# A change to a kernel

A Trainium2 kernel in raw Bass. Each change is traced through the code before it is run; then its result is given, and at the end why.

## The inputs

From the reference program:

~~~python
kernel_name = 'mk_xattn_ffn_d2_seqx_r8_266f6f'
~~~

The reference program's inputs, by name, type and shape:

~~~text
x: float32 [16, 56, 512]
ctx_4096: float32 [16, 1500, 512]
L0_xattn_conv_w: float32 [1, 2, 7]
L0_xattn_bn_gamma: float32 [1]
L0_xattn_bn_beta: float32 [1]
L0_ffn_router_w: float32 [512, 16]
L0_ffn_router_b: float32 [16]
L0_ffn_router_bias: float32 [16]
L0_ffn_ew1: float32 [16, 512, 128]
L0_ffn_eb1: float32 [16, 128]
L0_ffn_ew2: float32 [16, 512, 128]
L0_ffn_eb2: float32 [16, 128]
L0_ffn_ew3: float32 [16, 128, 512]
L0_ffn_eb3: float32 [16, 512]
L0_ffn_sw1: float32 [512, 256]
L0_ffn_sb1: float32 [256]
L0_ffn_sw2: float32 [512, 256]
L0_ffn_sb2: float32 [256]
L0_ffn_sw3: float32 [256, 512]
L0_ffn_sb3: float32 [512]
L1_xattn_Wq: float32 [512, 512]
L1_xattn_bq: float32 [512]
L1_xattn_Wk: float32 [512, 512]
L1_xattn_bk: float32 [512]
L1_ffn_W_base: float32 [512, 512]
L1_ffn_b_base: float32 [512]
L1_ffn_W_gate: float32 [8, 512]
L1_ffn_W_thr: float32 [512]
L1_ffn_b_thr: float32 [1]
L1_ffn_A_w: float32 [8, 16, 512]
L1_ffn_B_w: float32 [8, 512, 16]
~~~

## The kernel

This version passes the check below. Parts that the changes do not touch are left out, as marked.

~~~python
from contextlib import ExitStack
import concourse.bass as bass
from concourse import mybir
F32 = mybir.dt.float32
I32 = mybir.dt.int32
U32 = mybir.dt.uint32
BF16 = mybir.dt.bfloat16
ALU = mybir.AluOpType
ACT = mybir.ActivationFunctionType
AX = mybir.AxisListType
P = 128
BIG = 3.4028235e38
EPS = 1e-5
class Chain:
    def __init__(self, eng, sem, base=0):
        self.eng, self.sem, self.base, self.n = eng, sem, base, 0
    def step(self, ins):
        self.n += 1
        return ins.then_inc(self.sem, 1)
    def settle(self, upto=None):
        self.eng.wait_ge(self.sem, self.base + (self.n if upto is None else upto))
# ... lines 22 to 24 left out
def bass_xattn_ffn_layers(nc, A, out):
    x_dram, ctx_dram = A["x"], A["ctx_4096"]
    B, C, D = x_dram.shape
    S = ctx_dram.shape[1]
    KD = D // P
    E, INTER = A["L0_ffn_ew1"].shape[0], A["L0_ffn_ew1"].shape[2]
    SP = 125
    SPLIT = 112
    SJ = S // SP
    SG = SJ // 4
# ... lines 35 to 41 left out
    T = B // 2
# ... lines 43 to 51 left out
    GR = 4
# ... lines 53 to 55 left out
    with ctx:
        def sb(name, shape, dt=F32):
            return ctx.enter_context(nc.sbuf_tensor(name, shape, dt))
        def sem(name):
            return ctx.enter_context(nc.semaphore(name))
# ... lines 61 to 63 left out
        xnat = sb("xnat", [P, T, D])
# ... lines 65 to 72 left out
        wq = work[:, 0:2048].rearrange("p (k n) -> p k n", k=KD)
# ... lines 74 to 92 left out
        turned = [(work[:, PIECE * n:PIECE * (n + 1)] if n < 6 else hsh[:, PIECE * (n - 6):PIECE * (n - 5)])
                  .rearrange("p (j y i) -> p j y i", j=SJ, y=2) for n in range(8)]
# ... lines 95 to 100 left out
        got = [slots[:, 2 * SJ * D + D * n:2 * SJ * D + D * (n + 1)] for n in range(2 * T)]
# ... lines 102 to 105 left out
        probs = spare[:, 1024:1024 + SJ * P].rearrange("p (j n) -> p j n", j=SJ)
        probsT = spare[:, 2560:2560 + SJ * P].rearrange("p (j n) -> p j n", j=SJ)
# ... lines 108 to 112 left out
        SPAD = SJ * P
# ... lines 114 to 133 left out
        pathmean = sb("pathmean", [P, P])
        ones = sb("ones", [P, P])
        lower = sb("lower", [P, GR * GR + T * E])
        reset = sb("reset", [P, KD * C])
# ... lines 138 to 158 left out
        cw_bc = sb("cw_bc", [P, 16])
# ... lines 160 to 186 left out
        place, second_gate = (a[:, :, :].rearrange("p k c -> p (k c)")[:, 0:T * E].rearrange("p (t e) -> p t e", t=T) for a in (f1, f2))
# ... lines 188 to 191 left out
        STEPS = KD * SG
        late = slots[:, SJ * D:]
        slot = [a.rearrange("p (j d) -> p j d", j=SJ) for a in [slots[:, 0:SJ * D]] + [late[:, s * SJ * D:(s + 1) * SJ * D] for s in range(3)]]
        ctxT = [late[:, SJ * D + s * KD * S:SJ * D + (s + 1) * KD * S].rearrange("p (k s) -> p k s", k=KD) for s in range(2)]
# ... lines 196 to 199 left out
        names = """bf_ready ident_loaded edge_ready past_done fb_finished conv_loaded conv_bands gated b12_loaded rows_loaded sums_done partial_ready counts_done cmp_done dve_s pool_sel
            sel_ready flag_ready fb_tp_done fb_evac dve_fb dve_red pool_cr pool_over full_ready fsum_done
            fb_done wait_over act_over zeroed bias_loaded x_loaded const_loaded w_loaded tp_done tp_evac
            xn_stored ew_loaded sh_loaded picked_ready ranks_done slots_ready x_rows_done x_rows_ready y_rows_ready blocks_ready copy12_ready copy3_ready tx_done
            xbT_ready hb_done hb_summed hb_silu hb_ready hbT_done hbT_ready yb_done yb_ready combined
            ctxT_free ln_var ln_root ln_ready lnT_done lnT_evac pre_done pre_evac conv_in bn_a bn_b bn_c
            sig_in sig_out delta_ready delta_done delta_added router_done gates_ready gateT_done
            gateT_evac y_added h_done silu_done hT_ready y_done dve_ln dve_conv dve_rt dve_at dve_fin
            pool_bias experts_done o_half q_done q_evac qr_ready qbk_done qbk_ready block_turned
            s_done neg_bias exp_done pt_done pt_evac o_done o_added gl_done gl_copied exp9 w_ready hw_ready
            hwT_done hwT_evac fin_done fin_added stored last_var last_root last_ready last_turned last_xT_evac pre_dve pre_cc logits_exp stats_done dve_qb""".split()
        s = {n: sem(n) for n in names}
        ctx_loaded = [sem(f"ctx_loaded{n}") for n in range(2)]
        cslot_loaded = [sem(f"cslot_loaded{n}") for n in range(4)]
        first_loaded = [sem(f"first_loaded{n}") for n in range(SG)]
        fb_loaded = [sem(f"fb_loaded{n}") for n in range(2)]
        xb_loaded = [sem(f"xb_loaded{n}") for n in range(4)]
        yb_stored = [sem(f"yb_stored{n}") for n in range(4)]
        gathered = [sem(f"gathered{n}") for n in range(T)]
        block = ctx.enter_context(nc.Block())
        @block.sync
        def _(sp):
            sp.dma_start(ident[:, :], A["ident"]).then_inc(s["ident_loaded"], 16)
# ... lines 223 to 249 stand in the diff
                for c in range(KD):
                    weights(bw[:, c, :].rearrange("p (e r) -> p e r", e=E1),
                            A["L1_ffn_B_w"][:, c * P:(c + 1) * P, :].rearrange("e p r -> p e r"))
            def small_weights():
                weights(rw[:, :, :], A["L0_ffn_router_w"].rearrange("(k p) n -> p k n", p=P))
                weights(eb3[0:E, :], A["L0_ffn_eb3"])
                weights(eb3[E:E + 1, :], row(A["L0_ffn_sb3"]))
                weights(route[:, :], A["route"])
                weights(rb_bc[:, 0, :], row(A["L0_ffn_router_b"]).broadcast_to([P, E]))
                weights(rb_bc[:, 1, :], row(A["L0_ffn_router_bias"]).broadcast_to([P, E]))
                weights(bthr_bc[:, :], row(A["L1_ffn_b_thr"]).broadcast_to([P, 1]))
            def load(dst, src):
                sp.dma_start(dst, src).then_inc(s["rows_loaded"], 16)
            def row_weights():
                load(rows12[0:4, :], A["L1_ffn_W_thr"].rearrange("(k p) -> k p", p=P))
                load(rows12[4:8, :], A["L1_xattn_bk"].rearrange("(k p) -> k p", p=P))
                load(rows12[8:12, :], A["L1_xattn_bq"].rearrange("(k p) -> k p", p=P))
                load(gaterows, A["L1_ffn_W_gate"])
                for m in range(2):
                    load(b12rows[1:ES - 1, m, :], A[f"L0_ffn_eb{m + 1}"])
                    for h in range(2):
# ... lines 271 to 278 stand in the diff
                      8: lora_b, 9: small_weights, 10: row_weights}
            for b in range(2, B):
                next_ctx(b, b % 2)
                if b in beside:
                    beside[b]()
# ... lines 284 to 294 stand in the diff
                for m in range(2):
                    sp.dma_start(w12[:, :, m], A[f"L0_ffn_ew{m + 1}"][e].rearrange("(k p) n -> p k n", p=P)).then_inc(s["ew_loaded"], 16)
                sp.dma_start(ew[:, e, 1024:1536], A["L0_ffn_ew3"][e]).then_inc(s["ew_loaded"], 16)
            sp.wait_ge(s["pre_evac"], PRE_ACT - 2)
            for m in range(2):
                sp.dma_start(sw12[:, :, m * 256:(m + 1) * 256],
                             A[f"L0_ffn_sw{m + 1}"].rearrange("(k p) n -> p k n", p=P)).then_inc(s["sh_loaded"], 16)
            sp.dma_start(sw3, A["L0_ffn_sw3"].rearrange("(h p) n -> p h n", p=P)).then_inc(s["sh_loaded"], 16)
            for m in range(2):
                sp.dma_start(b12_bc[:, :, m * INTER:(m + 1) * INTER],
                             A[f"L0_ffn_eb{m + 1}"].unsqueeze(0).broadcast_to([P, E, INTER])).then_inc(s["b12_loaded"], 16)
            for t in range(T):
                sp.wait_ge(s["ln_ready"], T + t + 1)
                sp.dma_start(xn[t * P:(t + 1) * P, :], normed[:, t, :]).then_inc(s["xn_stored"], 16)
            for n in range(NB):
                sp.wait_ge(s["yb_ready"], n + 1)
                sp.dma_start(ys[n * P:(n + 1) * P, :], yb[n % 4]).then_inc(yb_stored[n % 4], 16)
# ... lines 312 to 320 stand in the diff
                if n == 2:
                    sp.wait_ge(s["combined"], T)
                for h in range(2):
                    cslot_load(n, n, h)
            with sp.Fori(0, T // 2 - 1) as i:
                for p in range(2):
                    for h in range(2):
                        sp.wait_ge(s[("o_half", "o_done")[h]], 2 * i + p + 1 + 2 * h)
                        for a in range(2):
                            cslot_load(4 * i + 2 * p + a + 4, 2 * p + a, h)
            for t in range(T):
                sp.wait_ge(s["fin_added"], t + 1)
                for j in range(2):
                    sp.dma_start(out[2 * t + j], xnat[R * j:R * j + C, t, :]).then_inc(s["stored"], 16)
# ... lines 335 to 344 stand in the diff
            pool.wait_ge(s["zeroed"], 5)
            def split(b, p):
                pool.wait_ge(s["sel_ready"], b + 1)
                pool.sem_inc(s["pool_over"], 1)
                cols = bass.ds(b * R, C)
                pool.tensor_tensor(crucial[:, :, cols], sel[p][:, :, :], xnT[:, :, cols], ALU.mult).then_inc(s["pool_cr"], 1)
                pool.wait_ge(s["pool_cr"], b + 1)
                pool.sem_inc(s["pool_over"], 1)
                pool.tensor_tensor(xnT[:, :, cols], xnT[:, :, cols], crucial[:, :, cols], ALU.subtract).then_inc(s["pool_sel"], 1)
# ... lines 354 to 369 left out
            def base_bias(t):
                pool.wait_ge(s["last_ready"], t + 1)
                rows = xnat[:, bass.ds(t, 1), :]
# ... lines 373 to 379 left out
        def _(act):
            act.sem_inc(s["tp_evac"], 4)
            def ln_root(stage):
                act.wait_ge(s["ln_var"], stage + 1)
                act.activation(lns[:, :], lnv[:, :], ACT.Sqrt).then_inc(s["ln_root"], 1)
            def ln_evac(stage, tiles=range(T)):
                for t in tiles:
                    act.wait_ge(s["lnT_done"], stage * T + t + 1)
                    act.activation(xnT[:, :, t * P:(t + 1) * P],
                                   bank[4 + t % 4].rearrange("p (k n) -> p k n", k=KD), ACT.Copy).then_inc(s["lnT_evac"], 1)
            def evac(b, p, m, order=ORDER):
                g = order[m]
                act.wait_ge(s["tp_done"], b * KD * SG + m + 1)
                act.activation(ctxT[p][:, g // SG, (g % SG) * GW:(g % SG + 1) * GW],
                               bank[m % 4][:, 0:GW], ACT.Copy).then_inc(s["tp_evac"], 1)
            def partial_copy(b, hp):
                act.wait_ge(s["sums_done"], b * HALVES + hp + 1)
                act.activation(partial[hp % 2], bank[4 + hp % 2][:, 0:2 * P], ACT.Copy).then_inc(s["partial_ready"], 1)
            def past(b, p, k):
                if k == 0:
                    act.wait_ge(s["edge_ready"], b + 1)
                    act.wait_ge(s["tp_evac"], (b + 1) * KD * SG + 4)
# ... lines 402 to 405 left out
            def search(b, p, last=False):
                for hp in range(HALVES):
                    if not last:
                        if hp == 0:
                            act.wait_ge(s["cmp_done"], b * 2 * HALVES)
                            act.wait_ge(s["sel_ready"], b)
                        evac(b + 1, 1 - p, 2 * hp)
                    partial_copy(b, hp)
                    if not last:
# ... lines 415 to 431 stand in the diff
            search(B - 1, 1, last=True)
            act.wait_ge(s["flag_ready"], 1)
            with act.If(act.value_load(flag[0:1, 0:1], min_val=0, max_val=1) > 0):
                act.sem_inc(s["fb_evac"], 4)
                with act.Fori(0, T) as i:
                    for p in range(2):
                        act.wait_ge(s["ctxT_free"], 2 * i + p + 1)
                        for g in range(KD * SG):
                            act.wait_ge(s["fb_tp_done"], (2 * i + p) * KD * SG + g + 1)
                            act.activation(ctxT[p][:, g // SG, (g % SG) * GW:(g % SG + 1) * GW],
# ... lines 442 to 444 left out
            def pre(dst, src):
                act.activation(dst, src, ACT.Copy).then_inc(s["pre_evac"], 1)
# ... lines 447 to 488 left out
            for h in range(2):
                mine = slice(4 * h, 4 * h + 4)
                act.wait_ge(s["ln_var"], 2 + h)
                act.activation(lns[:, mine], lnv[:, mine], ACT.Sqrt).then_inc(s["ln_root"], 1)
                ln_evac(1, range(4 * h, 4 * h + 4))
# ... lines 494 to 532 left out
            def pair_root(g):
                act.wait_ge(s["ln_var"], 3 + g + 1)
                act.activation(lns[:, 2 * g:2 * g + 2], lnv[:, 2 * g:2 * g + 2], ACT.Sqrt).then_inc(s["ln_root"], 1)
            def pair_xT(g):
                for t in (2 * g, 2 * g + 1):
                    act.wait_ge(s["lnT_done"], 2 * T + t + 1)
                    act.activation(xnT[:, :, t * P:(t + 1) * P], bank[1 + t % 2].rearrange("p (k n) -> p k n", k=KD),
                                   ACT.Copy).then_inc(s["lnT_evac"], 1)
# ... lines 541 to 575 left out
            def attention(pair, g, p, last=False, first=False):
                if not first:
# ... lines 578 to 582 left out
                act.activation(probs[:, :, (QD - 1) * QR:SP], PS4[:, QD - 1, 0:SJ * LAST].rearrange("p (j i) -> p j i", j=SJ), ACT.Exp,
                               bias=am[:, 2:3], scale=SCALE, accum_out=am[:, 7:8]).then_inc(s["exp_done"], 1)
                act.activation(probs[:, :, 0:(QD - 1) * QR].rearrange("p j (r i) -> p r j i", r=QD - 1),
                               PS4[:, 0:QD - 1, 0:SJ * QR].rearrange("p r (j i) -> p r j i", j=SJ), ACT.Exp,
                               bias=am[:, 2:3], scale=SCALE, accum_out=am[:, 3:4]).then_inc(s["exp_done"], 1)
                for g3 in range(SG):
                    act.wait_ge(s["pt_done"], pair * SG + g3 + 1)
                    act.activation(probsT[0:SP, 4 * g3:4 * g3 + 4, :], bank[PT_BANK[g3]][0:SP, :].rearrange("p (j n) -> p j n", j=4),
                                   ACT.Copy).then_inc(s["pt_evac"], 1)
                if not last:
# ... lines 593 to 597 left out
            attention(0, bass.ds(0, 1), 1, first=True)
# ... lines 599 to 603 left out
            attention(T - 1, None, None, last=True)
# ... lines 605 to 607 left out
        def _(pe):
            pe.sem_inc(s["o_done"], 2)
            pe.sem_inc(s["s_done"], 4)
            def mm(o, l, r, first, last):
                return pe.matmul(o, l, r, start=first, stop=last)
            def ln_turn(stage, beside=None):
                for t in range(T):
                    pe.wait_ge(s["ln_ready"], stage * T + t + 1)
                    if t >= 4:
                        pe.wait_ge(s["lnT_evac"], stage * T + t - 3)
                    for k in range(KD):
                        ins = pe.transpose(bank[4 + t % 4][:, k * P:(k + 1) * P], normed[:, t, k * P:(k + 1) * P], ident[:, :])
                    ins.then_inc(s["lnT_done"], 1)
                    if beside:
                        beside(t)
            pe.wait_ge(s["ident_loaded"], 16)
            def turn_ctx(b, p, m, order=ORDER):
                g = order[m]
                pe.wait_ge(s["tp_evac"], b * KD * SG + m + 1)
                for q in range(4):
                    ins = pe.transpose(bank[m % 4][:, q * SP:(q + 1) * SP],
                                       slot[p][0:SP, 4 * (g % SG) + q, (g // SG) * P:(g // SG + 1) * P], ident[0:SP, 0:SP])
                ins.then_inc(s["tp_done"], 1)
            def half_sum(b, hp, j):
                h = hp % 2
                pe.wait_ge(s["cmp_done"], b * 2 * HALVES + hp * 2 + j + 1)
                for q in range(SJ):
                    ins = pe.matmul(bank[4 + h][:, j * P:(j + 1) * P], above[2 * h + j][:, q * P:(q + 1) * P],
                                    identb[:, :], start=q == 0, stop=q == SJ - 1)
                if j == 1:
                    ins.then_inc(s["sums_done"], 1)
            def half_counts(b, hp):
                h = hp % 2
                pe.wait_ge(s["partial_ready"], b * HALVES + hp + 1)
                for j in range(2):
                    ins = pe.matmul(bank[6 + h][:, j:j + 1], partial[h][:, j * P:(j + 1) * P], onesb[:, 0:1],
                                    start=True, stop=True)
                ins.then_inc(s["counts_done"], 1)
            def search(b, p, nxt=None, last=False):
                for hp in range(HALVES):
# ... lines 648 to 654 stand in the diff
                        turn_ctx(b + 1, 1 - p, 2 * hp + 1)
                    half_counts(b, hp)
            def first_search():
                for hp in range(HALVES):
# ... lines 659 to 676 stand in the diff
            search(B - 1, 1, last=True)
            pe.wait_ge(s["full_ready"], 1)
            mm(bank[4][0:1, 0:1], ones[:, 0:1], fsum[:, :], True, True).then_inc(s["fsum_done"], 1)
            pe.wait_ge(s["flag_ready"], 1)
# ... lines 681 to 687 stand in the diff
                                ins = pe.transpose(bank[g % 4][:, q * SP:(q + 1) * SP],
                                                   slot[p][0:SP, 4 * (g % SG) + q, (g // SG) * P:(g // SG + 1) * P], ident[0:SP, 0:SP])
                            ins.then_inc(s["fb_tp_done"], 1)
# ... lines 691 to 722 left out
            def j_mq(x):
                def build(b):
                    for k in range(KD):
                        ins = mm(b, wq[:, k, x * P:(x + 1) * P], wk[:, k, :], k == 0, k == KD - 1)
                    return ins
                return build
            def j_uv_rows(b):
                for k in range(KD):
                    for m, (w, at) in enumerate(((wq, 4), (wk, 8))):
# ... lines 732 to 762 left out
            mm(bank[1][:, 0:2], pathmean[:, :], bnmv[:, 0:2, 0], True, True).then_inc(s["bn_a"], 1)
            pe.wait_ge(s["bn_b"], 2)
            mm(bank[1][:, 2:4], pathmean[:, :], sm[:, 0:2], True, True).then_inc(s["bn_a"], 1)
# ... lines 766 to 779 left out
            assert job.total == PRE_ACT
            def router(t):
                pe.wait_ge(s["lnT_evac"], T + t + 1)
# ... lines 783 to 785 left out
            ln_turn(1, lambda t: router(t - 2) if t >= 2 else None)
# ... lines 787 to 808 left out
            pe.wait_ge(s["lnT_evac"], 2 * T)
# ... lines 810 to 875 left out
            pe.sem_inc(s["experts_done"], 1)
# ... lines 877 to 888 left out
            def pair_turn(g):
                for t in (2 * g, 2 * g + 1):
                    pe.wait_ge(s["ln_ready"], 2 * T + t + 1)
                    if t >= 2:
                        pe.wait_ge(s["lnT_evac"], 2 * T + t - 1)
# ... lines 894 to 896 left out
            def pair_q(g):
                pe.wait_ge(s["lnT_evac"], 2 * T + 2 * g + 2)
# ... lines 899 to 917 left out
            def score(pair, m):
# ... lines 919 to 921 left out
                for y in range(2):
                    for a in range(2):
                        rows = slice(R * a, R * a + R)
                        for r in range(QD):
                            lanes = slice(QR * r, QR * (r + 1))
                            n = QR if r < QD - 1 else LAST
                            ins = mm(bank[r][rows, 0:SJ * n], qr[lanes, 2 * (m % 2) + y, m // 2, rows],
# ... lines 929 to 952 left out
            def attention(pair, p, first=False):
                for m in range(CH):
                    score(pair, m)
                    if not first:
# ... lines 957 to 960 left out
                if not first:
# ... lines 962 to 964 left out
                for g in range(SG):
                    if g == SG - 1 and not first:
                        pe.wait_ge(s["fin_added"], pair)
                    for q in range(4):
                        ins = pe.transpose(bank[PT_BANK[g]][0:SP, q * P:(q + 1) * P], probs[:, 4 * g + q, 0:SP], ident[:, :])
                    ins.then_inc(s["pt_done"], 1)
                pe.wait_ge(s["o_added"], pair + 1)
                for j in range(SJ):
                    if j % 4 == 0:
                        pe.wait_ge(s["pt_evac"], pair * SG + j // 4 + 1)
                    for a in range(2):
                        rows = slice(R * a, R * a + R)
                        ins = mm(bank[7][rows, :], probsT[0:SP, j, rows], slot[2 * p + a][0:SP, j, :], j == 0, j == SJ - 1)
                    if j == SJ // 2 - 1:
                        ins.then_inc(s["o_half"], 1)
                ins.then_inc(s["o_done"], 1)
            pe.sem_inc(s["o_added"], 1)
            attention(0, 0, first=True)
# ... lines 983 to 991 left out
        def _(dve):
            ln = Chain(dve, s["dve_ln"])
            def layernorm(stage, stats=True):
                if stats:
                    for t in range(T):
                        ln.step(dve.bn_stats(bnst[:, t, :], xnat[:, t, :]))
                    ln.settle()
                for t in range(T):
                    ln.step(dve.bn_aggr(bnmv[:, t, :], bnst[:, t, :]))
                ln.settle()
                dve.tensor_scalar(lnv[:, :], bnmv[:, :, 1], EPS, None, ALU.add).then_inc(s["ln_var"], 1)
                dve.wait_ge(s["ln_root"], stage + 1)
                ln.link(dve.reciprocal(lnr[:, :], lns[:, :]))
                for t in range(T):
                    dve.tensor_scalar(normed[:, t, :], xnat[:, t, :], bnmv[:, t, 0:1], lnr[:, t:t + 1],
                                      ALU.subtract, ALU.mult).then_inc(s["ln_ready"], 1)
            dve.sem_inc(s["ctxT_free"], 2)
            dve.wait_ge(s["ident_loaded"], 16)
            ini = Chain(dve, s["pre_dve"])
            dve.tensor_copy(identb[:, :], ident[:, :]).then_inc(s["bf_ready"], 1)
            dve.memset(onesb[:, :], 1.0).then_inc(s["bf_ready"], 1)
            for k in range(KD):
# ... lines 1014 to 1020 stand in the diff
                rows = band[:, ch, 29:]
                ini.link(dve.tensor_scalar(rows, shifted[:, 0:P + 6], cw_bc[:, 7 * ch:7 * ch + 1], None, ALU.mult))
                for n in range(1, 7):
                    ini.link(dve.scalar_tensor_tensor(out=rows, in0=shifted[:, n:n + P + 6], scalar=cw_bc[:, 7 * ch + n:7 * ch + n + 1],
                                                      in1=rows, op0=ALU.mult, op1=ALU.add))
            dve.sem_inc(s["conv_bands"], 1)
            def bc(ap, n):
                return ap.unsqueeze(2).broadcast_to([P, KD, n])
            def over_wait():
                dve.sem_inc(s["wait_over"], 1)
            def sort_2(ch, b, p):
                dve.wait_ge(s["tp_evac"], b * KD * SG + KD + 4)
                ch.step(dve.memset(ladder[p][:, :, 0], BIG))
                ch.step(dve.memset(thr_ns[p][:, 1, :], 0.0))
                for k in range(KD):
                    ch.step(dve.max(ladder[p][:, k, 1:9], ctxT[p][:, k, 0:C]))
            def sort_3(ch, p, upto=None):
                ch.settle(upto)
                over_wait()
                ch.step(dve.tensor_tensor(ladder[p][:, :, 9:16], ladder[p][:, :, 1:8], ladder[p][:, :, 2:9], ALU.is_equal))
                ch.step(dve.tensor_scalar(edge[p], ladder[p][:, :, 8], -(1.0 - 2.0 ** -22), -1e-30, ALU.mult, ALU.add))
            def sort_4(ch, p, upto=None):
                ch.settle(upto)
                over_wait()
                dve.scalar_tensor_tensor(out=edge[p], in0=ladder[p][:, :, 8], scalar=-(1.0 + 2.0 ** -22), in1=edge[p],
                                         op0=ALU.mult, op1=ALU.min).then_inc(s["edge_ready"], 1)
                ch.step(dve.tensor_reduce(thr_ns[p][:, 0, 0:1], ladder[p][:, :, 9:16], AX.XY, ALU.add))
            def compare(p, n, h):
                w = 4 >> n
                for k in (2 * h, 2 * h + 1):
                    dve.tensor_scalar(above[k][:, 0:S], ctxT[p][:, k, :], ladder[p][:, k, w:w + 1], None, ALU.is_gt).then_inc(s["cmp_done"], 1)
            def picks(b, p):
                dve.wait_ge(s["pool_sel"], b + 1)
                over_wait()
                dve.tensor_tensor(sel[p][:, :, :], ctxT[p][:, :, 0:C], bc(ladder[p][:, :, 0], C), ALU.is_ge).then_inc(s["sel_ready"], 1)
# ... lines 1056 to 1062 left out
            def search(b, p, first=False, last=False):
                ch = Chain(dve, s["dve_s"], SORT_STEPS if first else SORT_STEPS - PICK_STEPS + b * SEARCH_STEPS)
                pieces = [] if first else [lambda: None, guards(ch, b - 1, 1 - p)]
                sorted_to = [0]
                def step(n, h, between=None):
                    w = 4 >> n
                    ks = slice(2 * h, 2 * h + 2)
                    counts = bank[6 + h][:, 0:2]
                    dve.wait_ge(s["counts_done"], b * HALVES + 2 * n + h + 1)
                    ch.step(dve.tensor_scalar(okay[:, ks], counts, TOPK - 0.5, None, ALU.is_lt))
                    judged = ch.n
                    if pieces:
                        pieces.pop(0)()
                    if between:
                        between(ch, 1 - p, sorted_to[0])
                        sorted_to[0] = ch.n
                    ch.settle(judged)
                    over_wait()
                    ch.step(dve.copy_predicated(ladder[p][:, ks, 0:w], okay[:, ks].unsqueeze(2).broadcast_to([P, 2, w]),
                                                ladder[p][:, ks, w:2 * w]))
# ... lines 1083 to 1108 stand in the diff
                        compare(p, n + 1, h)
                        if not last and (n, h) == (1, 1):
                            sort_2(ch, b + 1, 1 - p)
# ... lines 1112 to 1125 stand in the diff
                sort(ch0, 0)
            ch0.settle()
            dve.wait_ge(s["tp_evac"], KD * SG + 4)
# ... lines 1129 to 1139 stand in the diff
            end.settle()
            dve.wait_ge(s["pool_sel"], B + 2)
            ini.link(dve.tensor_scalar(full[:, :], full[:, :], TOPK - 0.5, None, ALU.is_gt))
            ini.link(dve.scalar_tensor_tensor(out=full[:, :], in0=past_least[:, :], scalar=2.0 * TOPK - S - 0.5, in1=full[:, :],
                                              op0=ALU.is_lt, op1=ALU.add))
            ini.link(dve.tensor_reduce(fsum[:, :], full[:, :], AX.X, ALU.add))
            dve.sem_inc(s["full_ready"], 1)
            dve.wait_ge(s["fsum_done"], 1)
            dve.tensor_scalar(flag[:, :], bank[4][0:1, 0:1], 0.5, None, ALU.is_gt).then_inc(s["flag_ready"], 1)
            def path_sums(rd):
# ... lines 1150 to 1154 left out
                rd.settle()
# ... lines 1156 to 1158 left out
            dve.sem_inc(s["conv_in"], 1)
            dve.wait_ge(s["flag_ready"], 1)
            with dve.If(dve.value_load(flag[0:1, 0:1], min_val=0, max_val=1) > 0):
                fb0 = Chain(dve, s["fb_done"])
                fb0.link(dve.tensor_tensor(xnT[:, :, :], xnT[:, :, :], crucial, ALU.add))
                with dve.Fori(0, T) as i:
                    for p in range(2):
                        b = 2 * i + p
                        ch = Chain(dve, s["dve_fb"], b * FALLBACK_STEPS)
                        dve.wait_ge(s["fb_evac"], (b + 1) * KD * SG + 4)
                        ch.link(dve.tensor_copy(cand[:, :, :], ctxT[p][:, :, 0:C]))
                        for r in range(NS // 8):
# ... lines 1171 to 1173 left out
                            ch.settle()
                            if r < NS // 8 - 1:
# ... lines 1176 to 1179 left out
                                ch.settle()
                        dve.sem_inc(s["ctxT_free"], 1)
# ... lines 1182 to 1189 left out
                        ch.link(dve.tensor_tensor_scan(flat(f2), reset[:, :], flat(f1), 0.0, ALU.mult, ALU.add))
# ... lines 1191 to 1197 left out
                        assert ch.n == FALLBACK_STEPS, ch.n
                path_sums(Chain(dve, s["dve_red"], 18))
                dve.sem_inc(s["fb_finished"], 1)
# ... lines 1201 to 1206 left out
            cv.settle()
            for path in range(2):
                cv.step(dve.bn_aggr(bnmv[:, path, :], bnst[:, path, :]))
            cv.settle()
            dve.sem_inc(s["bn_b"], 1)
# ... lines 1212 to 1216 left out
            dve.sem_inc(s["bn_b"], 1)
            dve.wait_ge(s["bn_a"], 3)
            cv.link(dve.tensor_scalar(sm[:, 4:6], bank[1][:, 2:4], EPS, None, ALU.add))
            dve.sem_inc(s["bn_c"], 1)
# ... lines 1221 to 1225 left out
            cv.settle()
            cv.link(dve.tensor_scalar(zc[:, :], zc[:, :], cw_bc[:, 14:15], cw_bc[:, 15:16], ALU.mult, ALU.add))
            cv.link(dve.tensor_scalar(zc[:, :], zc[:, :], 0.0, None, ALU.max))
            dve.sem_inc(s["sig_in"], 1)
# ... lines 1230 to 1234 left out
            def gates_of(k, path, h):
                at = (path * KD + k) * B + 8 * h
                return attA[:, at:at + 8].unsqueeze(2).broadcast_to([P, 8, R])
            for h in range(2):
                mine = slice(512 * h, 512 * h + 512)
# ... lines 1240 to 1243 left out
                cv.settle()
                dve.wait_ge(s["gated"], 16 * (h + 1))
                cv.link(dve.tensor_tensor(xnT[:, :, mine], xnT[:, :, mine], crucial[:, :, mine], ALU.add))
                dve.sem_inc(s["delta_ready"], 1)
            def delta_add(h):
                for t in range(4 * h, 4 * h + 4):
                    dve.wait_ge(s["delta_done"], t + 1)
                    dve.tensor_tensor(xnat[:, t, :], xnat[:, t, :], bank[t % 4], ALU.add).then_inc(s["delta_added"], 1)
            def half_stats(h):
                for t in range(4 * h, 4 * h + 4):
                    dve.wait_ge(s["delta_added"], t + 1)
                    ln.step(dve.bn_stats(bnst[:, t, :], xnat[:, t, :]))
# ... lines 1256 to 1261 left out
            def half_norm(h):
                mine = slice(4 * h, 4 * h + 4)
                dve.wait_ge(s["ln_root"], 2 + h)
# ... lines 1265 to 1285 left out
            dve.sem_inc(s["gates_ready"], 1)
# ... lines 1287 to 1327 left out
            dve.sem_inc(s["gates_ready"], 1)
            rt.link(dve.tensor_tensor(so_far.rearrange("p (t e) -> p t e", t=T), counted.rearrange("p (e t) -> p t e", e=E),
                                      picked, ALU.subtract))
            dve.sem_inc(s["picked_ready"], 1)
# ... lines 1332 to 1360 left out
            dve.sem_inc(s["slots_ready"], 1)
            dve.sem_inc(s["y_rows_ready"], 1)
# ... lines 1363 to 1376 left out
            dve.sem_inc(s["blocks_ready"], 1)
# ... lines 1378 to 1424 left out
            def pair_norm(g):
                pair = slice(2 * g, 2 * g + 2)
                ln.settle()
                for t in (2 * g, 2 * g + 1):
                    ln.step(dve.bn_aggr(bnmv[:, t, :], bnst[:, t, :]))
                ln.settle()
                dve.tensor_scalar(lnv[:, pair], bnmv[:, pair, 1], EPS, None, ALU.add).then_inc(s["ln_var"], 1)
                dve.wait_ge(s["ln_root"], 3 + g + 1)
                ln.link(dve.reciprocal(lnr[:, pair], lns[:, pair]))
                for t in (2 * g, 2 * g + 1):
                    dve.tensor_scalar(normed[:, t, :], xnat[:, t, :], bnmv[:, t, 0:1], lnr[:, t:t + 1],
# ... lines 1436 to 1443 left out
            for t in range(T):
                dve.wait_ge(s["y_done"], t + 1)
                dve.tensor_tensor(xnat[:, t, :], xnat[:, t, :], bank[OUT_BANK[t % 3]], ALU.add).then_inc(s["y_added"], 1)
                dve.wait_ge(gathered[t], 32)
                dve.wait_ge(s["y_added"], t + 1)
                for c in range(2):
                    rt.link(dve.scalar_tensor_tensor(out=xnat[:, t, :], in0=got[2 * t + c], scalar=gate12[:, c, t:t + 1],
                                                     in1=xnat[:, t, :], op0=ALU.mult, op1=ALU.add))
                dve.sem_inc(s["combined"], 1)
                ln.step(dve.bn_stats(bnst[:, t, :], xnat[:, t, :]))
# ... lines 1454 to 1458 left out
            def block_turn(pair, p, m):
                dve.wait_ge(s["s_done"], CH * pair + m + 1)
                for a in range(2):
                    lines = slot[2 * p + a].rearrange("p j (y n) -> p j y n", y=KD)[:, :, 2 * (m % 2):2 * (m % 2) + 2, QR * (m // 2):QR * (m // 2) + QR]
                    dve.transpose(turned[2 * (m % 4) + a], lines).then_inc(s["block_turned"], 1)
            tile = Chain(dve, s["dve_fin"])
            def tile_norm(t):
# ... lines 1466 to 1471 left out
                dve.tensor_scalar(last_norm.unsqueeze(1), xnat[:, bass.ds(t, 1), :], bnmv[:, 0, 0:1], lnr[:, 0:1],
                                  ALU.subtract, ALU.mult).then_inc(s["last_ready"], 1)
            def tile_logits(t):
# ... lines 1475 to 1482 left out
                dve.sem_inc(s["w_ready"], 1)
# ... lines 1484 to 1490 left out
            def tile_products(t):
# ... lines 1492 to 1497 left out
                w = lg2[:, 0, 0:E1].unsqueeze(2).broadcast_to([P, E1, RK])
                dve.tensor_tensor(last_hw.rearrange("p (e r) -> p e r", e=E1),
                                  last_gl[:, 0:P].rearrange("p (e r) -> p e r", e=E1), w, ALU.mult).then_inc(s["hw_ready"], 1)
            def tile_add(t):
                dve.wait_ge(s["pool_bias"], t + 1)
                dve.wait_ge(s["fin_done"], t + 1)
                rows = xnat[:, bass.ds(t, 1), :]
                dve.tensor_tensor(rows, rows, bank[TAIL_BANK].unsqueeze(1), ALU.add).then_inc(s["fin_added"], 1)
            def attention(pair, p, loads, first=False):
                at = Chain(dve, s["dve_at"], pair * 6)
                tile.n, tile.base = 0, 0 if first else (pair - 1) * TILE_STEPS
                if not first:
                    tile_norm(pair - 1)
                for m in range(4, CH):
                    block_turn(pair, p, m)
                    if not first and m == 6:
                        tile_logits(pair - 1)
                if not first:
# ... lines 1516 to 1518 left out
                at.step(dve.tensor_reduce(gmax[:, 0:1], PS4[:, 0:QD - 1, 0:SJ * QR], AX.XY, ALU.max))
                at.step(dve.tensor_reduce(gmax[:, 1:2], bank[QD - 1][:, 0:SJ * LAST], AX.X, ALU.max))
                at.settle()
                at.link(dve.tensor_reduce(am[:, 0:1], gmax, AX.X, ALU.max))
                q = qbk[:, bass.ds(pair, 1)]
                at.link(dve.tensor_scalar(am[:, 1:2], am[:, 0:1], q, None, ALU.add))
                dve.tensor_scalar(am[:, 2:3], am[:, 1:2], q, -SCALE, ALU.subtract, ALU.mult).then_inc(s["neg_bias"], 1)
                if not first:
# ... lines 1527 to 1533 stand in the diff
                at.link(dve.tensor_tensor(am[:, 3:4], am[:, 3:4], am[:, 7:8], ALU.add))
                at.link(dve.reciprocal(am[:, 4:5], am[:, 3:4]))
                dve.wait_ge(s["o_done"], pair + 3)
                xr = xnat[:, bass.ds(pair, 1), :]
                dve.scalar_tensor_tensor(out=xr, in0=bank[7].unsqueeze(1), scalar=am[:, 4:5], in1=xr,
                                         op0=ALU.mult, op1=ALU.add).then_inc(s["o_added"], 1)
                dve.wait_ge(s["o_added"], pair + 2)
                over_wait()
# ... lines 1542 to 1548 stand in the diff
            attention(1, 1, 2)
            with dve.Fori(1, T // 2 - 1) as i:
                for p in range(2):
                    attention(2 * i + p, p, i + 1 + p)
# ... lines 1553 to 1563 left out
SORT_STEPS = 2 + 4 + 2 + 1
PICK_STEPS = 2
HALVES = 6
SEARCH_STEPS = SORT_STEPS + PICK_STEPS + HALVES * 3
# ... lines 1568 to 1575 stand in the diff
        'L0_ffn_router_bias', 'L0_ffn_ew1', 'L0_ffn_eb1', 'L0_ffn_ew2', 'L0_ffn_eb2', 'L0_ffn_ew3', 'L0_ffn_eb3',
        'L0_ffn_sw1', 'L0_ffn_sb1', 'L0_ffn_sw2', 'L0_ffn_sb2', 'L0_ffn_sw3', 'L0_ffn_sb3', 'L1_xattn_Wq', 'L1_xattn_bq',
        'L1_xattn_Wk', 'L1_xattn_bk', 'L1_ffn_W_base', 'L1_ffn_b_base', 'L1_ffn_W_gate', 'L1_ffn_W_thr', 'L1_ffn_b_thr',
        'L1_ffn_A_w', 'L1_ffn_B_w']
def _constants():
    import numpy as np
    p = np.arange(128)
    first = np.ones((8, 16), np.float32)
    first[:, 0] = 0.0
    low = [np.tril(np.ones((4, 4), np.float32), -1).reshape(-1), first.reshape(-1)]
    reset = np.ones((4, 56), np.float32)
    reset[:, 0] = 0.0
# ... lines 1588 to 1595 left out
    return {"route": route,
            "ident": np.eye(128, dtype=np.float32),
            "pathmean": np.full((128, 128), 1.0 / 128, np.float32),
            "lower": np.tile(np.concatenate(low), (128, 1)),
            "reset": np.tile(reset.reshape(-1), (128, 1))}
def kernel(**inputs):
# ... lines 1602 to 1606 left out
    arrays, A = {}, {}
    given = {n: inputs[n] for n in _INS}
    given.update(_constants())
    for name, v in given.items():
        a = _np.ascontiguousarray(v)
        arrays[f"in_{name}_dram"] = a
        A[name] = nc.dram_tensor(f"in_{name}_dram", a.shape, _mybir.dt.from_np(a.dtype), kind="ExternalInput").ap()
    out = nc.dram_tensor("out_0_dram", (16, 56, 512), _mybir.dt.float32, kind="ExternalOutput").ap()
    bass_xattn_ffn_layers(nc, A, out)
    r = _run(nc, [arrays], core_ids=[0])
    return r.results[0]["out_0_dram"]
~~~

## The check

Each version is built for the chip and then run in the instruction-level simulator with its race detector on. The run must end, and the outputs must be finite and agree with the reference within bounds. A version can fail by a data race, a semaphore race, a deadlock, NaN or inf, wrong values, a read of memory that it has not written, or a refusal by the build. The simulator fills memory that was never written with NaN and refuses most reads of bytes that still belong to an earlier tile.

## Change 1, to the kernel above

~~~diff
--- before.py
+++ after.py
@@ -223,27 +223,28 @@
             def rows_load(dst, src, loaded):
                 for rows in (slice(0, SPLIT), slice(SPLIT, SP)):
                     sp.dma_start(dst[rows], src[rows]).then_inc(loaded, 16)
-            def ctx_load(b, p):
-                rows_load(slot[p], ctx_dram[b].rearrange("(j p) d -> p j d", p=SP), ctx_loaded[p])
-            first = ctx_dram[0].rearrange("(j p) d -> p j d", p=SP)
-            for g in range(SG):
-                j = slice(4 * g, 4 * g + 4)
-                rows_load(slot[0][:, j], first[:, j], first_loaded[g])
-            sp.sem_inc(ctx_loaded[0], 32)
+            def ctx_part(b, place, j, loaded):
+                if j.start == 0:
+                    rows_load(place[:, 0], ctx_dram[b][0:SP], loaded)
+                    j = slice(1, j.stop)
+                rest = ctx_dram[b][SP:].rearrange("(p j) d -> p j d", p=SP)
+                rows_load(place[:, j], rest[:, j.start - 1:j.stop - 1], loaded)
+            def ctx_load(b, p, loaded):
+                ctx_part(b, slot[p], slice(0, SJ), loaded[p])
+            for b in range(2):
+                for g in range(SG):
+                    ctx_part(b, slot[b], slice(4 * g, 4 * g + 4), first_loaded[g])
+                sp.sem_inc(ctx_loaded[b], CTX_LOADS * 16)
             def row(a):
                 return a.rearrange("(a n) -> a n", a=1)
-            for dst, src in ((cw_bc[:, 0:14], A["L0_xattn_conv_w"].rearrange("a c k -> a (c k)").broadcast_to([P, 14])),
-                             (cw_bc[:, 14:15], row(A["L0_xattn_bn_gamma"]).broadcast_to([P, 1])),
-                             (cw_bc[:, 15:16], row(A["L0_xattn_bn_beta"]).broadcast_to([P, 1]))):
-                sp.dma_start(dst, src).then_inc(s["conv_loaded"], 16)
-            sp.wait_ge(s["zeroed"], 1)
+            sp.wait_ge(s["zeroed"], 4)
             for j in range(2):
                 sp.dma_start(xnat[R * j:R * j + C, :, :],
                              x_dram.rearrange("(t j) c d -> j c t d", j=2)[j]).then_inc(s["x_loaded"], 16)
-            ctx_load(1, 1)
-            sp.dma_start(pathmean[:, :], A["pathmean"]).then_inc(s["const_loaded"], 16)
-            sp.dma_start(lower[:, :], A["lower"]).then_inc(s["const_loaded"], 16)
-            sp.dma_start(reset[:, :], A["reset"]).then_inc(s["const_loaded"], 16)
+            def constants():
+                sp.dma_start(pathmean[:, :], A["pathmean"]).then_inc(s["const_loaded"], 16)
+                sp.dma_start(lower[:, :], A["lower"]).then_inc(s["const_loaded"], 16)
+                sp.dma_start(reset[:, :], A["reset"]).then_inc(s["const_loaded"], 16)
             def weights(dst, src):
                 sp.dma_start(dst, src).then_inc(s["w_loaded"], 16)
             def lora_b():
@@ -271,8 +272,9 @@
                         load(b12rows[h * (ES - 1):h * (ES - 1) + 1, m, :], A[f"L0_ffn_sb{m + 1}"].rearrange("(h p) -> h p", p=P)[h:h + 1])
             def next_ctx(b, p):
                 sp.wait_ge(s["tp_done"], (b - 1) * KD * SG)
-                ctx_load(b, p)
-            beside = {4: lambda: weights(wq, A["L1_xattn_Wq"].rearrange("(k p) n -> p k n", p=P)),
+                ctx_load(b, p, ctx_loaded)
+            beside = {3: constants,
+                      4: lambda: weights(wq, A["L1_xattn_Wq"].rearrange("(k p) n -> p k n", p=P)),
                       5: lambda: weights(wk, A["L1_xattn_Wk"].rearrange("(k p) n -> p k n", p=P)),
                       6: lambda: weights(wb, A["L1_ffn_W_base"].rearrange("(k p) n -> p k n", p=P)),
                       7: lambda: weights(aw, A["L1_ffn_A_w"].rearrange("e r d -> (e r) d")),
@@ -284,11 +286,11 @@
             sp.wait_ge(s["flag_ready"], 1)
             with sp.If(sp.value_load(flag[0:1, 0:1], min_val=0, max_val=1) > 0):
                 for p in range(2):
-                    rows_load(slot[p], ctx_dram[p].rearrange("(j p) d -> p j d", p=SP), fb_loaded[p])
+                    ctx_load(p, p, fb_loaded)
                 with sp.Fori(1, T) as i:
                     for p in range(2):
                         sp.wait_ge(s["fb_tp_done"], (2 * i + p - 1) * KD * SG)
-                        rows_load(slot[p], ctx_dram[2 * i + p].rearrange("(j p) d -> p j d", p=SP), fb_loaded[p])
+                        ctx_load(2 * i + p, p, fb_loaded)
                 sp.wait_ge(s["fb_finished"], 1)
             for e in range(E):
                 w12 = ew[:, e, 0:1024].rearrange("p (k m n) -> p k m n", k=KD, m=2)
@@ -312,9 +314,7 @@
             sp.wait_ge(s["experts_done"], 1)
             sp.dma_start(base_bc, row(A["L1_ffn_b_base"]).broadcast_to([P, D])).then_inc(s["bias_loaded"], 16)
             def cslot_load(b, n, h):
-                src = ctx_dram[b].rearrange("(p j) d -> p j d", p=SP)
-                j = slice(h * SJ // 2, (h + 1) * SJ // 2)
-                rows_load(slot[n][:, j], src[:, j], cslot_loaded[n])
+                ctx_part(b, slot[n], slice(h * SJ // 2, (h + 1) * SJ // 2), cslot_loaded[n])
             for t in range(T):
                 sp.wait_ge(gathered[t], 32)
             for n in range(4):
@@ -335,10 +335,10 @@
             sp.wait_ge(s["stored"], 32 * T)
         @block.gpsimd
         def _(pool):
-            pool.memset(xnat[:, :, :], 0.0).then_inc(s["zeroed"], 1)
             pool.memset(ones[:, :], 1.0).then_inc(s["zeroed"], 1)
             pool.memset(shifted, 0.0).then_inc(s["zeroed"], 1)
             pool.memset(band[:, :, :], 0.0).then_inc(s["zeroed"], 1)
+            pool.memset(xnat[:, :, :], 0.0).then_inc(s["zeroed"], 1)
             pool.wait_ge(s["lnT_evac"], T)
             pool.memset(crucial, 0.0).then_inc(s["zeroed"], 1)
             pool.sem_inc(s["pool_sel"], 2)
@@ -415,17 +415,20 @@
                         evac(b + 1, 1 - p, 2 * hp + 1)
                     for k in PAST[hp]:
                         past(b, p, k)
+            for dst, src in ((cw_bc[:, 0:14], A["L0_xattn_conv_w"].rearrange("a c k -> a (c k)").broadcast_to([P, 14])),
+                             (cw_bc[:, 14:15], A["L0_xattn_bn_gamma"].rearrange("(a n) -> a n", a=1).broadcast_to([P, 1])),
+                             (cw_bc[:, 15:16], A["L0_xattn_bn_beta"].rearrange("(a n) -> a n", a=1).broadcast_to([P, 1]))):
+                act.dma_start(dst, src).then_inc(s["conv_loaded"], 16)
             for g in range(KD * SG):
                 evac(0, 0, g, FIRST_ORDER)
             for hp in range(HALVES):
                 partial_copy(0, hp)
                 if hp < 4:
                     past(0, 0, hp)
-                if hp == 3:
-                    ln_root(0)
-                    ln_evac(0)
                 for g in FIRST_NEXT[hp]:
-                    evac(1, 1, g)
+                    evac(1, 1, g, FIRST_ORDER)
+            ln_root(0)
+            ln_evac(0)
             with act.Fori(0, T - 1) as i:
                 for p in range(2):
                     search(2 * i + 1 + p, 1 - p)
@@ -648,7 +651,7 @@
                     half_sum(b, hp, 0)
                     if not last:
                         if hp == 0:
-                            pe.wait_ge(ctx_loaded[1 - p], nxt * 32)
+                            pe.wait_ge(ctx_loaded[1 - p], nxt * CTX_LOADS * 16)
                         turn_ctx(b + 1, 1 - p, 2 * hp)
                     half_sum(b, hp, 1)
                     if not last:
@@ -659,18 +662,18 @@
                     half_sum(0, hp, 0)
                     half_sum(0, hp, 1)
                     half_counts(0, hp)
-                    if hp == 3:
-                        ln_turn(0)
-                        pe.wait_ge(s["lnT_evac"], T)
-                        pe.wait_ge(ctx_loaded[1], 32)
                     for m in FIRST_NEXT[hp]:
-                        turn_ctx(1, 1, m)
+                        if m % KD == 0:
+                            pe.wait_ge(first_loaded[m // KD], 128 if m == 0 else 64)
+                        turn_ctx(1, 1, m, FIRST_ORDER)
             for g in range(SG):
-                pe.wait_ge(first_loaded[g], 32)
+                pe.wait_ge(first_loaded[g], 64 if g == 0 else 32)
                 for m in range(KD):
                     turn_ctx(0, 0, KD * g + m, FIRST_ORDER)
             pe.wait_ge(s["bf_ready"], 2 + KD)
             first_search()
+            ln_turn(0)
+            pe.wait_ge(s["lnT_evac"], T)
             with pe.Fori(0, T - 1) as i:
                 for p in range(2):
                     search(2 * i + 1 + p, 1 - p, i + 2)
@@ -681,7 +684,7 @@
             with pe.If(pe.value_load(flag[0:1, 0:1], min_val=0, max_val=1) > 0):
                 with pe.Fori(0, T) as i:
                     for p in range(2):
-                        pe.wait_ge(fb_loaded[p], (i + 1) * 32)
+                        pe.wait_ge(fb_loaded[p], (i + 1) * CTX_LOADS * 16)
                         for g in range(KD * SG):
                             pe.wait_ge(s["fb_evac"], (2 * i + p) * KD * SG + g + 1)
                             for q in range(4):
@@ -1014,7 +1017,7 @@
                 dve.memset(above[k][:, S:], 0.0).then_inc(s["bf_ready"], 1)
             ini.link(dve.memset(full[:, :], 0.0))
             ini.link(dve.memset(past_least[:, :], 0.0))
-            dve.wait_ge(s["zeroed"], 4)
+            dve.wait_ge(s["zeroed"], 3)
             dve.wait_ge(s["conv_loaded"], 48)
             ini.link(dve.tensor_copy(shifted[:, 6:6 + P], ident[:, :]))
             for ch in range(2):
@@ -1083,26 +1086,6 @@
                     halved = ch.n
                     ch.step(dve.copy_predicated(thr_ns[p][:, 1, ks], okay[:, ks], counts))
                     ch.settle(halved)
-                if first:
-                    for n in range(2):
-                        for h in range(2):
-                            step(n, h)
-                            compare(p, n + 1, h)
-                    dve.wait_ge(s["zeroed"], 2)
-                    dve.wait_ge(s["x_loaded"], 32)
-                    layernorm(0)
-                    for h in range(2):
-                        step(2, h)
-                    picks(b, p)
-                    sort_2(ch, b + 1, 1 - p)
-                    sort_3(ch, 1 - p)
-                    sort_4(ch, 1 - p)
-                    ch.settle()
-                    dve.wait_ge(s["tp_evac"], (b + 2) * KD * SG + 4)
-                    for h in range(2):
-                        compare(1 - p, 0, h)
-                    assert ch.n == SEARCH_STEPS - PICK_STEPS, ch.n
-                    return
                 for n in range(2):
                     for h in range(2):
                         step(n, h)
@@ -1112,14 +1095,14 @@
                             sorted_to[0] = ch.n
                 step(2, 0, None if last else sort_3)
                 if not last:
-                    dve.wait_ge(s["tp_evac"], (b + 2) * KD * SG)
+                    dve.wait_ge(s["tp_evac"], (b + 2) * KD * SG + (2 if first else 0))
                     compare(1 - p, 0, 0)
                 step(2, 1, None if last else sort_4)
                 picks(b, p)
                 if not last:
                     dve.wait_ge(s["tp_evac"], (b + 2) * KD * SG + 4)
                     compare(1 - p, 0, 1)
-                assert ch.n == SEARCH_STEPS - (SORT_STEPS if last else 0), ch.n
+                assert ch.n == SEARCH_STEPS - (SORT_STEPS if last else PICK_STEPS if first else 0), ch.n
             ch0 = Chain(dve, s["dve_s"])
             sort_2(ch0, 0, 0)
             for sort in (sort_3, sort_4):
@@ -1129,11 +1112,13 @@
             for h in range(2):
                 compare(0, 0, h)
             search(0, 0, first=True)
-            dve.wait_ge(s["const_loaded"], 48)
+            dve.wait_ge(s["x_loaded"], 32)
+            layernorm(0)
             with dve.Fori(0, T - 1) as i:
                 for p in range(2):
                     search(2 * i + 1 + p, 1 - p)
             search(B - 1, 1, last=True)
+            dve.wait_ge(s["const_loaded"], 48)
             end = Chain(dve, s["dve_s"], SORT_STEPS - PICK_STEPS + B * SEARCH_STEPS - SORT_STEPS)
             end.settle()
             guards(end, B - 1, 1)()
@@ -1527,7 +1512,7 @@
                     tile_add(pair - 1)
                 if loads is not None:
                     for a in range(2):
-                        dve.wait_ge(cslot_loaded[2 * (1 - p) + a], loads * 64)
+                        dve.wait_ge(cslot_loaded[2 * (1 - p) + a], loads * HALF_LOADS * 16)
                     for m in range(4):
                         block_turn(pair + 1, 1 - p, m)
                 dve.wait_ge(s["exp_done"], 2 * pair + 2)
@@ -1542,7 +1527,7 @@
                 dve.bn_stats(bnst[:, 0, :], xr).then_inc(s["stats_done"], 1)
                 assert first or tile.n == TILE_STEPS, tile.n
             for a in range(2):
-                dve.wait_ge(cslot_loaded[a], 64)
+                dve.wait_ge(cslot_loaded[a], HALF_LOADS * 16)
             for m in range(4):
                 block_turn(0, 0, m)
             attention(0, 0, 1, first=True)
@@ -1568,8 +1553,10 @@
 FALLBACK_STEPS = 1 + 20 + 16 + 3 + 6 + 1 + 2
 ORDER = [0, 3, 6, 9, 1, 2, 4, 5, 7, 8, 10, 11]
 FIRST_ORDER = [0, 3, 6, 9, 1, 4, 7, 10, 2, 5, 8, 11]
-FIRST_NEXT = [[], [], [], [], [0, 1, 2, 3, 4, 5], [6, 7, 8, 9, 10, 11]]
+FIRST_NEXT = [[], [0, 1, 2, 3], [], [4, 5, 6, 7], [], [8, 9, 10, 11]]
 PAST = [[0], [1], [], [2], [3], []]
+CTX_LOADS = 4
+HALF_LOADS = 6
 W_LOADS = 4 + 4 + 1 + 1 + 2 + 1 + 2
 ROW_LOADS = 3 + 1 + 6
 _INS = ['x', 'ctx_4096', 'L0_xattn_conv_w', 'L0_xattn_bn_gamma', 'L0_xattn_bn_beta', 'L0_ffn_router_w', 'L0_ffn_router_b',
~~~

### Trace

1. Hunks in order.
- sync loads: `ctx_part` replaces the "(j p)" layout. Block 0 holds rows 0..124, and blocks 1..11 hold row 125+11p+(j-1). Both batches load through `first_loaded[g]`. The conv loads leave this queue, `zeroed` becomes 4, and `constants()` becomes a function.
- `next_ctx` and `beside`: `ctx_load` is now given `ctx_loaded`, and constants are issued at b=3.
- fallback loads: `fb_loaded` through `ctx_load`.
- `cslot_load`: goes through `ctx_part`.
- gpsimd: the `xnat` memset moves to fourth.
- scalar: conv DMAs are issued here, `ln_root(0)` and `ln_evac(0)` move after the six passes, and batch 1 uses FIRST_ORDER.
- tensor: new counts; `ln_turn(0)` moves after `first_search()`.
- vector: `zeroed` 3, the special first branch of `search` is removed, and `layernorm(0)` moves after `search(0, 0, first=True)`. The `const_loaded` wait moves later.
- constants: FIRST_NEXT, CTX_LOADS=4, HALF_LOADS=6.

2. Shapes. FIRST_ORDER has 12 entries and KD=4, so SG=3, SJ=12 and S=1500. `ctx_dram[b][SP:]` has 1375 rows = 125*11. Part g=0 loads place 0 and places 1..3 from rest 0:3. g=1 takes places 4..7 from rest 3:7, and g=2 takes places 8..11 from rest 7:11. Every row is placed exactly once. Columns 0..55 of `ctxT` remain context rows 0..55, which `sort_2`, `picks` and `cand` read. The threshold counts run over all columns and do not depend on their order. The layout holds.

3. Counts. A full load is two DMAs for block 0 and two for the rest: 4, so CTX_LOADS*16=64. Half 0 gives four DMAs and half 1 (slice 6..12) gives two: HALF_LOADS=6. For search(1), nxt=2: `ctx_loaded[0]` is 64 from `sem_inc` plus 64 from batch 2 = 128, the value waited for. Batch 3 on slot 1 matches in the same way.

4. `first_loaded`. Does `pe.wait_ge(first_loaded[g], 64 if g == 0 else 32)` identify batch 0? The queue issues batch 0 g=0 (+64), g=1 (+32), g=2 (+32), and then batch 1 with the same increments on the same three semaphores, with no wait in between. The Trainium skill's DMA page says that completion is not FIFO per issuing engine, and that two DMAs in flight on one semaphore can let a wait pass early. Increments of batch 1 can therefore help to meet the batch 0 wait. This is a possible semaphore race, and a possible data race on `slot[0]`. Before the change only batch 0 used these semaphores. The fault stays open as one that depends on completion order.

5. `zeroed` on gpsimd: ones 1, shifted 2, band 3, xnat 4. The vector engine waits for 3 before it writes `shifted` and `band`, and sync waits for 4 before it loads `xnat`. Each increment sits on its own memset. Waiting for 4 needs all four increments, and waiting for 3 can be met without `band` only if the xnat memset ended first. The gpsimd cores do not synchronise between instructions, but completion needs all eight cores, and each core takes the instructions in order. Thus the third completes no later than the fourth, and the counts fit.

6. Conv loads. The scalar queue issues three DMAs of 16 before its first evac, so the wait for 48 takes the whole total. Nothing earlier on that engine waits on the bands in the printed lines.

7. First search, batch 1 turns. Tensor pass hp=1 turns m=0..3, hp=3 turns 4..7 and hp=5 turns 8..11. Scalar evacuates the same lists. `sort_2(ch, 1, 1)` waits for `tp_evac` at 12+4+4=20, that is 4 initial, 12 of batch 0 and 4 of batch 1; those four are g=0,3,6,9, chunk 0 of each k. This fits. `compare(1,0,0)` waits for 24+2=26, ten evacs of batch 1, covering g=0,3,6,9,1,4,7,10,2,5. k=0 needs 0,1,2 and k=1 needs 3,4,5, all present. `above[0]` and `above[1]` are free because step(2,0) waited for `counts_done` 5.

8. Chain length. The first search has six steps of three and SORT_STEPS=9: 27. The assert wants SEARCH_STEPS 29 - 2 = 27. The base of b=1 is 7+29=36 = 9+27. This agrees.

9. `picks(0, 0)` now comes before `layernorm(0)`. Who feeds its wait? The line is `dve.wait_ge(s["pool_sel"], b + 1)`, so `pool_sel` >= 1. On gpsimd the order is:
`pool.wait_ge(s["lnT_evac"], T)`
`pool.memset(crucial, 0.0)`
`pool.sem_inc(s["pool_sel"], 2)`
The other increment is in `split`, which comes after this and itself waits for `sel_ready` b+1, produced by `picks`. So `pool_sel` stays 0 until `lnT_evac` is 8.

10. Can `lnT_evac` reach 8 on its own? Its increments come from `ln_evac(0)`, which waits for `lnT_done`. That comes from `ln_turn(0)`, whose first transpose waits for `ln_ready` 1. `ln_ready` comes from `layernorm(0)`, as does `ln_var`, which `ln_root(0)` needs. `layernorm(0)` stands after `search(0, 0, first=True)` on the vector engine, and that search contains `picks(b, p)`.

11. Run it by hand. Vector passes steps (0,0) to (2,1), then reaches `picks(0,0)` with `pool_sel`=0 and stops. Scalar finishes hp=5 and stops in `ln_root(0)` with `ln_var`=0. Tensor finishes `first_search()` and stops in `ln_turn(0)` with `ln_ready`=0. Gpsimd stands at `lnT_evac`=0 against 8. Nobody can move. Could another initial increment exist in left-out lines? The end wait `pool_sel` B+2=18 equals 2 plus 16 splits, and stage 1 waits for `lnT_evac` at T+t+1, which leaves stage 0 exactly eight. Neither count has room for an early extra one.

12. What did the removed branch do here? It ran `layernorm(0)` between compare and step(2,h), before `picks`, and tensor and scalar did their parts at hp==3. That satisfied the gpsimd wait before `picks`. The move removed this order and left the gpsimd lines unchanged.

13. Remaining places. `constants` at b=3 gives 48, waited for after the last search; the first printed uses of `pathmean` and `reset` are later. `x_loaded` 32 is waited for before `layernorm(0)`. The fallback wait (i+1)*64 matches `ctx_load`, and its next load is gated by `fb_tp_done`.

14. Weighing. The cycle vector `picks` -> gpsimd `lnT_evac` -> scalar/tensor layer norm -> vector `layernorm(0)` closes on every schedule. The shared `first_loaded` semaphore is a second fault, earlier in program time but dependent on how DMA completions are ordered and judged. The forecast is a hang in the first search, with the semaphore race as the runner-up.

Verdict before the run: it deadlocks (chance of passing: 3 in 100).

### Result

The version failed with a semaphore race.

~~~text
SemaphoreRace: PE (I-2257) waits for semaphore $232 first_loaded0 >= 64, which can be met by SP (I-53) (incremented it to 16), SP (I-54) (incremented it to 32), SP (I-55) (incremented it to 48), SP (I-56) (incremented it to 64) and also by SP (I-62) (incremented it to 80), SP (I-63) (incremented it to 96), SP (I-64) (incremented it to 112), SP (I-65) (incremented it to 128): on hardware the wait may pass after either.
~~~

## Trying a fix

Step 4 found this: PE's wait for `first_loaded0` >= 64 counts I-53 to I-56, batch 0, yet I-62 to I-65, batch 1, can fill it. Batch 1 needs ordering after each group's wait. Steps 9 to 12 hold too: `pool_sel` needs its initial increment before `lnT_evac`.

~~~diff
--- before.py
+++ after.py
@@ -234,4 +234,6 @@
             for b in range(2):
                 for g in range(SG):
+                    if b == 1:
+                        sp.wait_ge(s["tp_done"], KD * (g + 1))
                     ctx_part(b, slot[b], slice(4 * g, 4 * g + 4), first_loaded[g])
                 sp.sem_inc(ctx_loaded[b], CTX_LOADS * 16)
@@ -340,7 +342,7 @@
             pool.memset(band[:, :, :], 0.0).then_inc(s["zeroed"], 1)
             pool.memset(xnat[:, :, :], 0.0).then_inc(s["zeroed"], 1)
+            pool.sem_inc(s["pool_sel"], 2)
             pool.wait_ge(s["lnT_evac"], T)
             pool.memset(crucial, 0.0).then_inc(s["zeroed"], 1)
-            pool.sem_inc(s["pool_sel"], 2)
             pool.wait_ge(s["zeroed"], 5)
             def split(b, p):
~~~

`tp_done` at 4, 8 and 12 comes after PE's wait on the same group, so batch 1 cannot fill it. Its own waits take the whole totals, and no semaphore is added. The early `pool_sel` increment frees `picks(0, 0)`, while `crucial` is still cleared after the layer-norm turns. The risk is that `sel`, defined in left-out lines, shares bytes with `normed` or another early buffer; its role as a separate mask makes that less likely. Chance of passing: 77 in 100.

The patched version passed the check.

The pass confirms both hunks together; neither was tested alone, and the patched version was not run on a chip. The race is cured with more order than needed: batch 1's group g waits for `tp_done` at KD * (g + 1), the last turn of batch 0's group g, while its first turn, at KD * g + 1, already comes after PE's wait. Of batch 0's turns, the loads of that group can now overlap only those of later groups, and the x loads queued behind are held until the last group is turned. The forecast's remark on `sel` guessed at left-out lines. No other printed place needs mending.

## Why change 1 failed

The deciding rule is in the message, and the Trainium skill's DMA page gives the same one: two DMAs in flight on one semaphore can let a wait pass early. In the first kernel only batch 0 used `first_loaded`; batch 1 used `ctx_loaded[1]`.

The race is real on the chip as well. By that page's rule for k, a 13-row DMA (`slice(SPLIT, SP)`) uses 13 engines, and the sequencer posts the other 3 increments at once, before any data. Batch 1's early increments can thus release transposes of `slot[0]` rows that have not landed. g=1 and g=2 share the flaw at 32.

The second fault, the hang, has its own rule: an initial increment that a wait needs must not stand behind work that only follows that wait. `layernorm(0)` stood before `picks` in the first kernel, which protected `pool.sem_inc(s["pool_sel"], 2)`.

The trace in hindsight. Step 4 found the race, but left it open as "one that depends on completion order", and step 14 ranked it below the hang. The printed code settles the rank: nothing holds batch 1's issues back until the tensor engine's wait for 64, so either set of increments can help to meet it. The order in which the DMAs finish decides only whether a given run reads early; the check refuses the wait without needing such a run. That wait comes before `first_search()`, while the hang would stop the tensor engine only after it, in `ln_turn(0)`. Step 4 also did not use the 13-row split, which makes early increments certain.

The hang of steps 9 to 12 follows from the printed code. No run showed it: the race stopped the failing version first, and the patched version moves the `pool_sel` increment before the `lnT_evac` wait. The counts recomputed in steps 3, 7 and 8 are right.

To carry over. When a change lets a second batch of DMAs increment a semaphore that a first batch already uses, and a wait counts the first batch alone, check that something holds back the second batch's increments until that wait has passed, or until the increments that this wait counts have all arrived. If nothing does, rank the race by where its wait stands in the program, ahead of a hang that is reached later.
